# A change to a kernel

A Trainium2 kernel in raw Bass. Each change is traced through the code before it is run; then its result is given, and at the end why.

## The inputs

From the reference program:

~~~python
kernel_name = 'mk_early_fusion_d1_tok_img1024_r4_f0baee'
~~~

The reference program's inputs, by name, type and shape:

~~~text
x: float32 [4, 3, 96, 96]
txt: float32 [4, 512, 256]
L0_tok_W: float32 [768, 256]
L0_tok_b: float32 [256]
L0_tok_cls_token: float32 [1, 1, 256]
L0_tok_pos_emb: float32 [37, 256]
L0_attn_w_q: float32 [16, 64, 256]
L0_attn_w_k: float32 [16, 64, 256]
L0_attn_w_v: float32 [16, 64, 256]
L0_attn_w_o: float32 [1024, 256]
L0_ffn_kernel_router_DE: float32 [256, 8]
L0_ffn_kernel_gating_EDF: float32 [8, 256, 512]
L0_ffn_kernel_up_EDF: float32 [8, 256, 512]
L0_ffn_kernel_down_EFD: float32 [8, 512, 256]
~~~

## The kernel

This version passes the check below. Parts that the changes do not touch are left out, as marked.

~~~python
import math
from contextlib import ExitStack
import concourse.bass as bass
from concourse import mybir
F32 = mybir.dt.float32
F32R = mybir.dt.float32r
ALU = mybir.AluOpType
ACT = mybir.ActivationFunctionType
AX = mybir.AxisListType
B, CH, IMG, P = 4, 3, 96, 16
C = 256
CC = C // 128
# ... lines 13 to 16 left out
NT = 1 + TXT // 128
T = T0 + TXT
TP = 552
HT = TP // 2
H, D = 16, 64
HD = H * D
NPAIR = H // 2
E, F = 8, 512
FT = F // 128
WE = 2 * CC * F + FT * C
PIECES = [(k, min(k + 512, WE)) for k in range(0, WE, 512)]
# ... lines 28 to 30 left out
SIZE = [T0] + [128] * (NT - 1)
START = [0] + [T0 + 128 * i for i in range(NT - 1)]
SEEN = [START[i] + SIZE[i] for i in range(NT)]
# ... lines 34 to 41 left out
def chunk_tiles(c):
    lo, hi = CHUNKS[c]
    return [k for k, (at, _) in enumerate(DOWN) if lo <= at < hi]
# ... lines 45 to 53 left out
FIRST = STARTED[:len(TURNS) + 2] + [u for k, i in enumerate(DOWNWARD) for u in VALUES[2 * k:2 * k + 2] + [("S", 0, i)]]
ENDED = [("x2T", g) for g in range(len(TURNS))]
def turned_tokens(g):
    return START[TURNS[g][0]], START[TURNS[g][-1]] + SIZE[TURNS[g][-1]]
class Frame:
    def __init__(self, units, ready, free, hi, first_bank=0, held={}, values_apart=False):
        self.units, self.ready0, self.free0, self.hi0 = units, ready, free, hi
        self.banks, self.number, self.before, self.freed, self.hi = {}, {}, {}, {}, {}
        turn, count = first_bank, 0
        last = dict(held)
        for n, u in enumerate(units):
            if u[0] == "S":
                self.banks[u] = [0, 1, 2, 3] if u[2] == NT - 1 else [0, 1] if u[2] % 2 else [2, 3]
            elif u[0] in "QK":
                self.banks[u] = [0, 1] if u[0] == "Q" else [2, 3]
            elif values_apart and u[0] == "V":
                self.banks[u] = [4 + VALUES.index(u) % 4]
            else:
                self.banks[u] = [turn % 4]
# ... lines 73 to 76 left out
            self.before[u] = max([last.get(b, -free) for b in self.banks[u]])
            count += 2 if u[0] == "S" else 1
            self.freed[u] = count
            for b in self.banks[u]:
                last[b] = count - (len(self.banks[u]) == 4 and b < 2)
        self.n_ready, self.n_free, self.n_hi = len(units), count, len(self.hi)
        self.left = {b: n - count for b, n in last.items()}
    def is_ready(self, u):
        return self.ready0 + self.number[u]
# ... lines 86 to 89 left out
def batch_units(last):
    units = []
    for p in range(1, NPAIR):
# ... lines 93 to 95 left out
    units += [("O", i) for i in range(NT)]
    return units + ([] if last else VALUES[EARLY:]) + ENDED
def fusion_block_kernel(nc, x, txt, tok_w, tok_b, cls_token, pos_emb, w_q, w_k, w_v, w_o,
                        w_router, w_gate, w_up, w_down, out):
    ctx = ExitStack()
    with ctx:
        def sem(name):
            return ctx.enter_context(nc.semaphore(name))
        def keep(name, shape, dt=F32):
            return ctx.enter_context(nc.sbuf_tensor(name, shape, dt))
        acc = keep("acc", [128, B * (NT - 1), C])
        first = keep("first", [T0, B, C])
# ... lines 108 to 110 left out
        weights_a = keep("weights_a", [128, 3 * CC * HD], F32R)
        weights_b = keep("weights_b", [128, 3 * CC * HD], F32R)
        wehi, welo = ([w[:, s * WE:(s + 1) * WE] for s in range(2)] for w in (weights_a, weights_b))
        v_mem = keep("v_mem", [128, NT * HD])
        wraw = v_mem[:, 0:WE]
        we_raw_in, we_hi, we_lo = sem("we_raw_in"), sem("we_hi"), sem("we_lo")
        wr_in = sem("wr_in")
        work = ctx.enter_context(nc.psum_tensor("work", [128, 4, 512], F32))
        turned = [ctx.enter_context(nc.psum_tensor(f"turned{h}", [128, 512], F32)) for h in range(2)]
        y_text = ctx.enter_context(nc.psum_tensor("y_text", [128, 512], F32))
        y_first = ctx.enter_context(nc.psum_tensor("y_first", [128, 512], F32))
        banks = [work[:, k, :] for k in range(4)] + [turned[0], turned[1], y_text, y_first]
        def load_expert(sp, e):
            sp.dma_start(wraw[:, 0:CC * F].rearrange("p (c f) -> p c f", c=CC),
                         w_gate[e].rearrange("(c p) f -> p c f", p=128)).then_inc(we_raw_in, 16)
            sp.dma_start(wraw[:, CC * F:2 * CC * F].rearrange("p (c f) -> p c f", c=CC),
                         w_up[e].rearrange("(c p) f -> p c f", p=128)).then_inc(we_raw_in, 16)
            sp.dma_start(wraw[:, 2 * CC * F:].rearrange("p (f d) -> p f d", f=FT),
                         w_down[e].rearrange("(f p) d -> p f d", p=128)).then_inc(we_raw_in, 16)
        def split_upper(act, e, s, k):
            lo, hi = PIECES[k]
            act.wait_ge(we_raw_in, e * 48 + 48)
            nc.scalar.activation(wehi[s][:, lo:hi], wraw[:, lo:hi], ACT.Copy).then_inc(we_hi, 1)
        def split_lower(dve, e, s, k):
            lo, hi = PIECES[k]
            dve.wait_ge(we_hi, e * len(PIECES) + k + 1)
            nc.vector.tensor_tensor(welo[s][:, lo:hi], wraw[:, lo:hi], wehi[s][:, lo:hi].bitcast(F32),
                                    ALU.subtract).then_inc(we_lo, 1)
        with ExitStack() as one:
# ... lines 140 to 146 stand in the diff
            prob = sb("prob", [128, 2, 2, P_LEN])
            probT = sb("probT", [128, 2, 2, 512])
            probT0 = sb("probT0", [T0, 2, T0])
# ... lines 150 to 155 stand in the diff
            total = sb("total", [128, 2, NT, 2])
            share = sb("share", [128, 2, NT, 2])
            stats = sb("stats", [128, NT, 6])
            mean_var = sb("mean_var", [128, NT, 2])
            var_eps = sb("var_eps", [128, NT])
            rstd = sb("rstd", [128, NT])
            minus_half = sb("minus_half", [128, NT])
            pflat = prob[:, :, :, :].rearrange("p a h n -> p (a h n)")
# ... lines 164 to 169 stand in the diff
            COLS = 64 + T0
            px = x2T[0:2 * KP, :, :].rearrange("p a n -> p (a n)")[:, 0:2 * COLS * P].rearrange(
                "p (g s d) -> p g s d", g=2, d=P)
            w_in = [sem(f"w_in{m}") for m in range(3)]
            px_in = [sem(f"px_in{g}") for g in range(2)]
            px_shifted = [sem(f"px_shifted{g}") for g in range(2)]
            wo_in, tokw_in, extra_in, txt0_in, txt_in = (sem(n) for n in ("wo_in", "tokw_in", "extra_in", "txt0_in", "txt_in"))
            ident_made, mask_made, half_made = sem("ident_made"), sem("mask_made"), sem("half_made")
            px_zero = sem("px_zero")
            pads = sem("pads")
            w_turned, w_hi, w_lo = sem("w_turned"), sem("w_hi"), sem("w_lo")
            patch_ready, patch_done, extra_done = sem("patch_ready"), sem("patch_done"), sem("extra_done")
            unit_ready, unit_free = sem("unit_ready"), sem("unit_free")
            hi_done = sem("hi_done")
            stats_done, aggr_done, eps_done, rstd_done, xhat_done = (
                sem(n) for n in ("stats_done", "aggr_done", "eps_done", "rstd_done", "xhat_done"))
            h2_done = sem("h2_done")
            exp_done, share_done, norm_done, norm_dve_done = (
                sem(n) for n in ("exp_done", "share_done", "norm_done", "norm_dve_done"))
            turn_ready = [sem(f"turn_ready{h}") for h in range(2)]
# ... lines 190 to 195 stand in the diff
            one_batch = Frame(batch_units(False), 0, 0, 0, FIRST_BANK)
            held = {b: max(start.left[b], one_batch.left[b]) for b in range(4)}
            def frame_of(b, last):
                return Frame(batch_units(last), start.n_ready + b * one_batch.n_ready,
                             1 + start.n_free + b * one_batch.n_free, start.n_hi + b * one_batch.n_hi,
                             FIRST_BANK, held)
            def batches(eng, begin, body):
                begin(start)
# ... lines 204 to 208 left out
            with nc.Block() as block:
                W_UNITS = [(m, c, half) for m in range(3) for c in range(CC) for half in range(2)]
                @block.sync
                def _(sp):
                    def load_txt(b):
                        sp.dma_start(acc[:, b * (NT - 1):(b + 1) * (NT - 1), :], txt[b].rearrange(
                            "(r p) c -> p r c", p=128)).then_inc(txt_in if b else txt0_in, 16)
                    def load_images(g):
                        for side in range(2):
                            for ch in range(CH):
                                sp.dma_start(
# ... lines 220 to 222 left out
                    def shift_images(g):
                        sp.wait_ge(px_in[g], 16 * 2 * CH)
                        flat = px[:, g, :, :].rearrange("k s d -> k (s d)")
                        sp.dma_start(flat[KP:2 * KP, 0:COLS * P - DX], flat[0:KP, DX:COLS * P]).then_inc(px_shifted[g], 16)
                    def load_weights(m, w):
                        sp.dma_start(raw[m], w.rearrange("h d c -> (h d) c").rearrange(
                            "(r p) c -> p r c", p=128)).then_inc(w_in[m], 16)
                    load_weights(0, w_q)
                    for half in range(2):
                        for ch in range(CH):
                            row = half * KP + ch * P
                            sp.dma_start(tokw[row:row + P], tok_w.rearrange("(y x c) e -> c y x e", y=P, c=CH)[
                                ch][:, half * DX:half * DX + DX, :]).then_inc(tokw_in, 16)
                    sp.wait_ge(px_zero, 2)
                    load_images(0)
                    load_txt(0)
                    sp.dma_start(extra[:, 0, :], pos_emb).then_inc(extra_in, 16)
                    sp.dma_start(extra[0:1, 1, :], cls_token.rearrange("a b e -> (a b) e")).then_inc(extra_in, 16)
                    sp.dma_start(extra[1:T0, 1, :], tok_b.rearrange("(a e) -> a e", a=1).to_broadcast([NP, C])
                                 ).then_inc(extra_in, 16)
                    shift_images(0)
# ... lines 244 to 253 stand in the diff
                @block.gpsimd
                def _(pool):
                    nc.gpsimd.memset(ident[:, :], 1.0).then_inc(ident_made, 1)
                    pool.wait_ge(ident_made, 1)
                    nc.gpsimd.affine_select(out=ident[:, :], in_=ident[:, :], pattern=[[-1, 128]],
                                            compare_op=ALU.is_equal, fill=0.0, base=0,
                                            channel_multiplier=1).then_inc(ident_made, 1)
                    nc.gpsimd.memset(minus_half[:, :], -0.5).then_inc(half_made, 1)
                    nc.gpsimd.memset(mask[:, :], 0.0).then_inc(mask_made, 1)
                    pool.wait_ge(mask_made, 1)
                    nc.gpsimd.affine_select(out=mask[:, :], in_=mask[:, :], pattern=[[-1, TP + START[-1]]],
                                            compare_op=ALU.is_ge, fill=MASKED, base=START[-1],
# ... lines 266 to 271 left out
                    def norm(b, p):
                        for k, i in enumerate(DOWNWARD):
                            pool.wait_ge(share_done, (b * NPAIR + p) * NT + k + 1)
                            for h in [h for h in range(2) if (i, h) in BY_POOL]:
                                rows = prob[0:SIZE[i], p % 2, h, P_AT[i]:P_AT[i] + SEEN[i]]
                                nc.gpsimd.tensor_tensor(
                                    rows, rows, share[0:SIZE[i], p % 2, i, h:h + 1].to_broadcast(
                                        [SIZE[i], SEEN[i]]), ALU.mult).then_inc(norm_done, 1)
# ... lines 280 to 282 left out
                    def body(b, fr, last):
                        for p in range(NPAIR):
                            if p + 1 < NPAIR or not last:
                                norm(b, p + 1)
                            if p == NPAIR - 3 and not last:
# ... lines 288 to 291 left out
                def _(pe):
                    def patches(g):
                        pe.wait_ge(px_shifted[g], 16)
                        for d in range(DX):
                            mm = nc.tensor.matmul(turned[g][0:COLS, 0:C], px[:, g, :, d], tokw[:, d, :],
                                                  start=(d == 0), stop=(d == DX - 1))
                        mm.then_inc(patch_ready, 1)
                    def turn_weights(which):
                        for n, (m, c, half) in enumerate(W_UNITS):
# ... lines 301 to 306 left out
                            for r in range(4):
                                mm = nc.tensor.transpose(work[:, n % 4, r * 128:(r + 1) * 128],
                                                         raw[m][:, 4 * half + r, c * 128:(c + 1) * 128], ident[:, :])
                            mm.then_inc(w_turned, 1)
# ... lines 311 to 322 left out
                    def three(dst, a, m, first_, last_):
                        nc.tensor.matmul(dst, a[0], m[0], start=first_, stop=False)
                        nc.tensor.matmul(dst, a[0], m[1], start=False, stop=False)
                        return nc.tensor.matmul(dst, a[1], m[0], start=False, stop=last_)
                    def turn_x(fr, kind, n, groups=range(len(TURNS))):
                        for g in groups:
                            u, tiles = (kind, g), TURNS[g]
                            claim(fr, u)
                            for i in tiles:
# ... lines 332 to 334 left out
                                for c in range(CC):
                                    at = c * 256 + (i - tiles[0]) * 128
                                    mm = nc.tensor.transpose(work[:, fr.banks[u][0], at:at + SIZE[i]],
                                                             xhat[0:SIZE[i], i, c * 128:(c + 1) * 128],
                                                             ident[0:SIZE[i], 0:SIZE[i]])
                            mm.then_inc(unit_ready, 1)
                    def values(fr, units):
                        for u in units:
                            i, half = u[1:]
                            claim(fr, u, ("xT", next(g for g, tiles in enumerate(TURNS) if i in tiles)))
                            cols = slice(START[i], START[i] + SIZE[i])
                            n = slice(half * 512, half * 512 + 512)
                            for c in range(CC):
                                mm = three(banks[fr.banks[u][0]][0:SIZE[i], :], (xhi[:, c, cols], xlo[:, c, cols]),
                                           (whi[:, 2, c, n], wlo[:, 2, c, n]), c == 0, c == CC - 1)
                            mm.then_inc(unit_ready, 1)
                    def project(fr, kind, p):
# ... lines 352 to 355 left out
                        for s in range(2):
                            n = slice(s * HT, s * HT + HT)
                            for c in range(CC):
                                mm = three(work[:, fr.banks[u][s], 0:HT], (whi[:, m, c, rows], wlo[:, m, c, rows]),
                                           (xhi[:, c, n], xlo[:, c, n]), c == 0, c == CC - 1)
                        mm.then_inc(unit_ready, 1)
                    def scores(fr, p, i):
# ... lines 363 to 366 left out
                        cols = slice(START[i], START[i] + SIZE[i])
# ... lines 368 to 370 left out
                        for s, (lo, hi) in enumerate(parts):
                            for a, m in ((qk_hi, qk_hi), (qk_hi, qk_lo), (qk_lo, qk_hi)):
                                for h in range(2):
                                    rows = slice(64 * h, 64 * h + 64)
                                    bank = 2 * h + s if wide else fr.banks[u][h]
                                    mm = nc.tensor.matmul(work[0:SIZE[i], bank, 0:hi - lo],
                                                          a[rows, p % 2, 0, cols], m[rows, p % 2, 1, lo:hi],
                                                          start=(a is qk_hi and m is qk_hi), stop=(a is qk_lo))
                        mm.then_inc(unit_ready, 1)
                    def turn_p(b, p, j):
                        at_pair = b * NPAIR + p
                        for h in range(2):
                            pe.wait_ge(turn_done[h], 1 + at_pair * NTURN + j)
                            for i in reversed(range(max(j, 1), NT)):
# ... lines 385 to 391 left out
                                mm = nc.tensor.transpose(
                                    turned[h][0:SIZE[j], at:at + 128],
                                    prob[:, p % 2, h, P_AT[i] + START[j]:P_AT[i] + START[j] + SIZE[j]],
                                    ident[:, :])
                            mm.then_inc(turn_ready[h], 1)
                    def turn_first(b, p):
                        pe.wait_ge(y_done, 1 + b * NPAIR + p)
                        pe.wait_ge(norm_done, (b * NPAIR + p + 1) * len(BY_POOL))
                        pe.sem_inc(passed_pe, 1)
                        for h in range(2):
                            mm = nc.tensor.transpose(y_first[0:T0, 128 + 64 * h:128 + 64 * h + T0],
                                                     prob[0:T0, p % 2, h, 0:T0], ident[0:T0, 0:T0])
                        mm.then_inc(first0_ready, 1)
                    def weigh(b, p, j):
                        at_pair = b * NPAIR + p
                        if j == 0:
                            pe.wait_ge(y_done, 1 + at_pair)
                        at = START[max(j, 1)] - T0
# ... lines 410 to 413 left out
                        for h in range(2):
                            cols = slice(p * 128 + 64 * h, p * 128 + 64 * h + 64)
                            mm = nc.tensor.matmul(y_text[64 * h:64 * h + 64, at:512], v[0:SIZE[j], j, cols],
                                                  probT[0:SIZE[j], j % 2, h, 0:512 - at],
                                                  start=(j == 0), stop=(j == NT - 1))
                        mm.then_inc(pv_done, 1)
                    def weigh_first(b, p):
                        pe.wait_ge(first0_done, b * NPAIR + p + 1)
                        pe.sem_inc(passed_pe, 1)
                        for h in range(2):
                            cols = slice(p * 128 + 64 * h, p * 128 + 64 * h + 64)
                            mm = nc.tensor.matmul(y_first[64 * h:64 * h + 64, 0:T0], v[0:T0, 0, cols],
                                                  probT0[:, h, :], start=True, stop=True)
                        mm.then_inc(y_ready, 1)
                    def begin(fr):
                        for u in FIRST:
                            if u[0] == "xT":
                                pe.wait_ge(w_lo, len(W_UNITS) - 4 + fr.banks[u][0] + 1)
# ... lines 432 to 443 left out
                    def body(b, fr, last):
                        for p in range(NPAIR):
                            more = p + 1 < NPAIR or not last
                            nxt = (p + 1) % NPAIR
# ... lines 448 to 463 left out
                                    weigh(b, p, j + 1)
                                elif j + 2 > NT - 1:
                                    weigh(b, p, j)
                            weigh_first(b, p)
                            if p == NPAIR - 2 and not last:
                                turn_x(fr, "xT", norm_no(b, 0))
                        if not last:
                            values(fr, VALUES[:EARLY])
# ... lines 472 to 484 stand in the diff
                        turn_x(fr, "x2T", norm_no(b, 1, last))
                    batches(pe, begin, body)
                @block.scalar
                def _(act):
                    for n, (m, c, half) in enumerate(W_UNITS):
                        act.wait_ge(w_turned, n + 1)
                        nc.scalar.activation(whi[:, m, c, half * 512:(half + 1) * 512], work[:, n % 4, :], ACT.Copy,
                                             scale=Q_SCALE if m == 0 else 1.0).then_inc(w_hi, 1)
                    act.sem_inc(turn_done[0], 1)
                    act.sem_inc(y_done, 1)
                    def upper(fr, u, dst, src):
                        act.wait_ge(unit_ready, fr.is_ready(u))
                        nc.scalar.activation(dst, src, ACT.Copy).then_inc(hi_done, 1)
                    def upper_x(fr, groups=range(len(TURNS))):
                        for g in groups:
                            u = ("xT", g)
                            lo, hi = turned_tokens(g)
                            upper(fr, u, xhi[:, :, lo:hi],
                                  work[:, fr.banks[u][0], :].rearrange("p (c n) -> p c n", c=CC)[:, :, 0:hi - lo])
                    def upper_qk(fr, kind, p):
                        u = (kind, p)
                        upper(fr, u, qk_hi[:, p % 2, "QK".index(kind), :].rearrange("p (s n) -> p s n", s=2),
                              work[:, fr.banks[u][0]:fr.banks[u][0] + 2, 0:HT])
                    def expo(fr, p, i):
                        for h in range(2):
                            act.wait_ge(unit_free, fr.is_free(("S", p, i)) - 1 + h)
                            rows = prob[0:SIZE[i], p % 2, h, P_AT[i]:P_AT[i] + SEEN[i]]
                            nc.scalar.activation(rows, rows, ACT.Exp, scale=-1.0, bias=low[0:SIZE[i], p % 2, i, h:h + 1],
                                                 accum_out=total[0:SIZE[i], p % 2, i, h:h + 1]).then_inc(exp_done, 1)
                    def take_turned(b, p, j):
                        at_pair = b * NPAIR + p
                        act.wait_ge(turn_ready[0], at_pair * NTURN + j + 1)
                        act.wait_ge(pv_done, 1 + at_pair * NT + j - 1)
                        w = 512 - (START[max(j, 1)] - T0)
                        nc.scalar.activation(probT[0:SIZE[j], j % 2, 0, 0:w], turned[0][0:SIZE[j], 0:w],
                                             ACT.Copy).then_inc(turn_done[0], 1)
                    def take_first(b, p):
                        act.wait_ge(first0_ready, b * NPAIR + p + 1)
                        nc.scalar.activation(probT0[:, :, :], y_first[0:T0, 128:256].rearrange(
                            "p (h n) -> p h n", h=2)[:, :, 0:T0], ACT.Copy).then_inc(first0_done, 1)
                    def take_y(b, p):
                        act.wait_ge(y_ready, b * NPAIR + p + 1)
                        nc.scalar.activation(yT[:, p, 0:T0], y_first[:, 0:T0], ACT.Copy)
                        nc.scalar.activation(yT[:, p, T0:T], y_text[:, :], ACT.Copy).then_inc(y_done, 1)
                    def begin(fr):
                        for u in FIRST:
                            if u[0] == "xT":
                                upper_x(fr, [u[1]])
                            elif u[0] == "S":
# ... lines 534 to 539 stand in the diff
                            nxt = (p + 1) % NPAIR
                            if p:
                                take_y(b, p - 1)
                            if more and nxt:
                                upper_qk(fr, "Q", nxt)
                            take_turned(b, p, 0)
                            if more and nxt == 0:
                                upper_qk(fr, "Q", nxt)
                            if more:
                                upper_qk(fr, "K", nxt)
                            take_turned(b, p, 1)
                            take_first(b, p)
                            for j in range(NT):
                                if j + 2 < NT:
                                    take_turned(b, p, j + 2)
                                if more:
                                    expo(fr, nxt, NT - 1 - j)
# ... lines 557 to 565 stand in the diff
                    nc.vector.memset(px[:, :, 0:1, :], 0.0).then_inc(px_zero, 1)
                    nc.vector.memset(px[:, :, T0:65, :], 0.0).then_inc(px_zero, 1)
                    for t in (xhi, xlo):
                        nc.vector.memset(t[:, :, T:TP].bitcast(F32), 0.0).then_inc(pads, 1)
                    nc.vector.memset(var_eps[:, :], 1.0).then_inc(pads, 1)
                    def lower_weights(which):
                        for n, (m, c, half) in enumerate(W_UNITS):
                            if m != which:
# ... lines 574 to 577 left out
                            nc.vector.scalar_tensor_tensor(
                                out=dst, in0=work[:, n % 4, :], scalar=Q_SCALE if m == 0 else 1.0,
                                in1=top, op0=ALU.mult, op1=ALU.subtract).then_inc(w_lo, 1)
                    def add_patches(g):
                        dve.wait_ge(patch_ready, g + 1)
                        for side in range(2):
                            at = 64 * side
                            nc.vector.tensor_tensor(first[:, 2 * g + side, :], turned[g][at:at + T0, 0:C],
# ... lines 586 to 592 left out
                    def stats_of(b, i):
                        nc.vector.bn_stats(stats[0:SIZE[i], i, :], h_tile(b, i)).then_inc(stats_done, 1)
                    def mean_of_all(n):
                        dve.wait_ge(stats_done, (n + 1) * NT)
                        dve.sem_inc(passed_dve, 1)
                        for i in range(NT):
                            nc.vector.bn_aggr(mean_var[0:SIZE[i], i, :], stats[0:SIZE[i], i, :]).then_inc(aggr_done, 1)
# ... lines 600 to 603 left out
                    def xhat_of_all(b, n):
                        dve.wait_ge(rstd_done, n + 1)
                        for i in range(NT):
                            nc.vector.tensor_scalar(xhat[0:SIZE[i], i, :], h_tile(b, i), mean_var[0:SIZE[i], i, 0:1],
                                                    rstd[0:SIZE[i], i:i + 1], ALU.subtract, ALU.mult
                                                    ).then_inc(xhat_done, 1)
                    def lower(fr, u, dst, src, top):
                        dve.wait_ge(hi_done, fr.is_hi(u))
                        nc.vector.tensor_tensor(dst, src, top, ALU.subtract).then_inc(unit_free, 1)
                    def lower_x(fr, groups=range(len(TURNS))):
                        for g in groups:
                            u = ("xT", g)
                            lo, hi = turned_tokens(g)
                            lower(fr, u, xlo[:, :, lo:hi],
                                  work[:, fr.banks[u][0], :].rearrange("p (c n) -> p c n", c=CC)[:, :, 0:hi - lo],
                                  xhi[:, :, lo:hi].bitcast(F32))
                    def lower_qk(fr, kind, p):
                        u = (kind, p)
                        k = "QK".index(kind)
                        lower(fr, u, qk_lo[:, p % 2, k, :].rearrange("p (s n) -> p s n", s=2),
                              work[:, fr.banks[u][0]:fr.banks[u][0] + 2, 0:HT],
                              qk_hi[:, p % 2, k, :].bitcast(F32).rearrange("p (s n) -> p s n", s=2))
                    def take_values(fr, units):
                        for u in units:
                            i, half = u[1:]
                            dve.wait_ge(unit_ready, fr.is_ready(u))
                            nc.vector.tensor_copy(v[0:SIZE[i], i, half * 512:half * 512 + 512],
                                                  banks[fr.banks[u][0]][0:SIZE[i], :]).then_inc(unit_free, 1)
                    def masked(fr, p, i):
                        u = ("S", p, i)
                        dve.wait_ge(unit_ready, fr.is_ready(u))
                        dve.sem_inc(passed_dve, 1)
                        for h in range(2):
                            rows = slice(0, SIZE[i])
                            at = START[-1] - START[i]
                            if i == NT - 1:
                                src = work[rows, 2 * h:2 * h + 2, 0:HT]
                                dst = prob[rows, p % 2, h, P_AT[i]:P_AT[i] + TP].rearrange("p (s n) -> p s n", s=2)
                                m = mask[rows, 0:TP].rearrange("p (s n) -> p s n", s=2)
                            else:
                                src = work[rows, fr.banks[u][h], 0:SEEN[i]]
# ... lines 645 to 648 left out
                    def shares(b, p, i):
                        dve.wait_ge(exp_done, (b * NPAIR + p) * NS + 2 * DOWNWARD.index(i) + 2)
                        nc.vector.reciprocal(share[0:SIZE[i], p % 2, i, :],
                                             total[0:SIZE[i], p % 2, i, :]).then_inc(share_done, 1)
                    def norm_one(b, p):
                        i, h = BY_DVE
                        rows = prob[0:SIZE[i], p % 2, h, P_AT[i]:P_AT[i] + SEEN[i]]
                        dve.wait_ge(share_done, (b * NPAIR + p) * NT + DOWNWARD.index(i) + 1)
                        nc.vector.tensor_scalar(rows, rows, share[0:SIZE[i], p % 2, i, h:h + 1], None,
                                                ALU.mult).then_inc(norm_dve_done, 1)
                    def take_turned(b, p, j):
                        at_pair = b * NPAIR + p
                        dve.wait_ge(turn_ready[1], at_pair * NTURN + j + 1)
                        dve.wait_ge(pv_done, 1 + at_pair * NT + j - 1)
                        w = 512 - (START[max(j, 1)] - T0)
                        nc.vector.tensor_copy(probT[0:SIZE[j], j % 2, 1, 0:w],
                                              turned[1][0:SIZE[j], 0:w]).then_inc(turn_done[1], 1)
                    def begin(fr):
# ... lines 667 to 681 left out
                        for u in FIRST:
# ... lines 683 to 689 left out
                                i = u[2]
                                if i == NT - 1:
                                    dve.wait_ge(mask_made, 2)
                                masked(fr, 0, i)
                                if i < NT - 1:
                                    shares(0, 0, i + 1)
                                if i == BY_DVE[0] - 1:
                                    norm_one(0, 0)
# ... lines 698 to 703 stand in the diff
                        for p in range(NPAIR):
                            more = p + 1 < NPAIR or not last
                            nxt = (p + 1) % NPAIR
                            if more and nxt:
                                lower_qk(fr, "Q", nxt)
                            take_turned(b, p, 0)
                            if more and nxt == 0:
                                lower_qk(fr, "Q", nxt)
# ... lines 712 to 716 left out
                            if p == NPAIR - 3 and not last:
                                mean_of_all(norm_no(b, 0))
                            if p == NPAIR - 2 and not last:
# ... lines 720 to 726 left out
                                    shares(b, p + 1, NT - 1 - j)
                            if more:
                                shares(b, p + 1, 2)
                                norm_one(b, p + 1)
                                shares(b, p + 1, 1)
                            if more:
                                shares(b, p + 1, 0)
                            if p == NPAIR - 2 and not last:
# ... lines 735 to 751 stand in the diff
                            take_values(fr, VALUES[EARLY:EARLY + 2])
                        xhat_of_all(b, n)
                        if not last:
                            take_values(fr, VALUES[EARLY + 2:])
                        for g in range(len(TURNS)):
                            u = ("x2T", g)
                            lo, hi = turned_tokens(g)
                            dve.wait_ge(unit_ready, fr.is_ready(u))
                            src = work[:, fr.banks[u][0], :].rearrange("p (c n) -> p c n", c=CC)[:, :, 0:hi - lo]
# ... lines 761 to 766 left out
        with ExitStack() as two:
            def sb(name, shape, dt=F32):
                return two.enter_context(nc.sbuf_tensor(name, shape, dt))
            x2hi = sb("x2hi", [128, CC, NTOK], F32R)
            x2lo = sb("x2lo", [128, CC, NTOK], F32R)
            fhi = sb("fhi", [128, 2, FT, 512], F32R)
            flo = sb("flo", [128, 2, FT, 512], F32R)
            silu = sb("silu", [128, 2, 512])
            fuse = sb("fuse", [128, 2, 512])
            mixed = sb("mixed", [128, 2, C])
            logitT = sb("logitT", [E, NTOK])
            logit = sb("logit", [128, ND, E])
            pr = sb("pr", [128, ND, E])
            eq = sb("eq", [128, ND, E])
            ahead = sb("ahead", [128, E])
            euler = sb("euler", [128, ND])
            one_hot = sb("one_hot", [128, 2, ND, E])
            gatew = sb("gatew", [128, ND, E])
            wcol = sb("wcol", [128, 2, ND])
            r1 = sb("r1", [128, 8, ND])
            moved = sem("moved")
            x2_hi, x2_lo = sem("x2_hi"), sem("x2_lo")
            l_ready, l_done, l_zero, lt_ready, lt_done = (
                sem(n) for n in ("l_ready", "l_done", "l_zero", "lt_ready", "lt_done"))
            step = sem("step")
            ahead_made, x2_lo_rest = sem("ahead_made"), sem("x2_lo_rest")
            power_asked, power_given = sem("power_asked"), sem("power_given")
            exp_asked, exp_given = sem("exp_asked"), sem("exp_given")
            gu_ready, silu_done, fuse_done, fhi_done, flo_done = (
                sem(n) for n in ("gu_ready", "silu_done", "fuse_done", "fhi_done", "flo_done"))
            down_ready, down_done = sem("down_ready"), sem("down_done")
            wcol_done, stored = sem("wcol_done"), sem("stored")
# ... lines 799 to 807 left out
            with nc.Block() as block:
                def part(buf, s, what, *at):
                    if what == "down":
                        f = at[0]
                        o = 2 * CC * F + f * C
                        return buf[s][:, o:o + C]
# ... lines 814 to 817 left out
                def _(sp):
                    for b in range(B):
                        dst = mixed[T0 * b:T0 * (b + 1), 0, :] if b < 3 else mixed[0:T0, 1, :]
                        sp.dma_start(dst, first[:, b, :]).then_inc(moved, 16)
                    with sp.Fori(0, E - 1) as e:
                        sp.wait_ge(we_lo, (e + 1) * len(PIECES))
                        load_expert(sp, e + 1)
                    last = (E - 1) * ND
                    order = [k for c in range(NC) for k in chunk_tiles(c)]
                    for n, k in enumerate(order):
                        sp.wait_ge(down_done, DOWN_AHEAD + last + n + 1)
                        if k < B * (NT - 1):
                            b, i = k // (NT - 1), k % (NT - 1)
                            sp.dma_start(out[b, T0 + 128 * i:T0 + 128 * i + 128, :], acc[:, k, :]).then_inc(stored, 16)
                        elif k == B * (NT - 1):
                            for b in range(3):
                                sp.dma_start(out[b, 0:T0, :], mixed[T0 * b:T0 * (b + 1), 0, :]).then_inc(stored, 16)
                        else:
                            sp.dma_start(out[3, 0:T0, :], mixed[0:T0, 1, :]).then_inc(stored, 16)
                    sp.wait_ge(stored, 16 * (B * (NT - 1) + B))
# ... lines 838 to 847 left out
                def _(pool):
# ... lines 849 to 852 left out
                    for n in range(CC, len(SPLITS)):
                        c, lo, hi = SPLITS[n]
                        pool.wait_ge(x2_hi, n + 1)
                        nc.gpsimd.tensor_tensor(x2lo[:, c, lo:hi], x2T[:, c, lo:hi], x2hi[:, c, lo:hi].bitcast(F32),
                                                ALU.subtract).then_inc(x2_lo_rest, 1)
# ... lines 858 to 861 left out
                def _(pe):
                    pe.sem_inc(down_ready, 1)
                    def logits(n):
# ... lines 865 to 867 left out
                        for c in range(CC):
                            mm = nc.tensor.matmul(dbanks[2 + n % 2][0:E, 0:hi - lo], wr[:, c, :], x2T[:, c, lo:hi],
                                                  start=(c == 0), stop=(c == CC - 1))
                        mm.then_inc(lt_ready, 1)
                    def gate_up(e, s, c, f):
# ... lines 873 to 876 left out
                        for w, what in enumerate(("gate", "up")):
                            dst = work[:, bank + w, 0:hi - lo]
                            for k in range(CC):
# ... lines 880 to 883 left out
                                mm = nc.tensor.matmul(dst, wl, xh, start=False, stop=(k == CC - 1))
                        mm.then_inc(gu_ready, 1)
                    def down(e, s, c, t):
# ... lines 887 to 892 left out
                        dst = dbanks[(s * ND + n) % 4][0:rows, 0:C]
                        for f in range(FT):
# ... lines 895 to 898 left out
                            mm = nc.tensor.matmul(dst, fl, dh, start=False, stop=(f == FT - 1))
                        mm.then_inc(down_ready, 1)
                    def body(e, s, last):
                        for c, before in STEPS:
# ... lines 903 to 907 left out
                            if c == NC:
                                pe.wait_ge(we_lo, (e + 2) * len(PIECES))
# ... lines 910 to 918 left out
                    pe.wait_ge(we_lo, len(PIECES))
                    pe.wait_ge(x2_lo, CC)
                    for f in range(FT):
# ... lines 922 to 925 left out
                        elif f == 1:
                            pe.wait_ge(lt_done, NC)
                            for k, (at, rows) in enumerate(DOWN):
                                mm = nc.tensor.transpose(turned[0][0:rows, k * E:k * E + E], logitT[:, at:at + rows],
                                                         ident[0:E, 0:E])
                            mm.then_inc(l_ready, 1)
# ... lines 932 to 935 left out
                def _(act):
                    def upper_x2(n):
                        c, lo, hi = SPLITS[n]
                        nc.scalar.activation(x2hi[:, c, lo:hi], x2T[:, c, lo:hi], ACT.Copy).then_inc(x2_hi, 1)
                    def gate(e, s, c, f):
# ... lines 941 to 943 left out
                        nc.scalar.activation(silu[:, n % 2, 0:w], work[:, 2 * (n % 2), 0:w],
                                             ACT.Silu).then_inc(silu_done, 1)
                    def upper(e, s, c, f):
# ... lines 947 to 949 left out
                        nc.scalar.activation(fhi[:, (s * NC + c) % 2, f, 0:w], fuse[:, n % 2, 0:w],
                                             ACT.Copy).then_inc(fhi_done, 1)
                    def body(e, s, last):
                        for c, before in STEPS:
# ... lines 954 to 957 left out
                            for f in range(FT):
# ... lines 959 to 964 left out
                                if c < 4 and f % 2 and not last:
                                    split_upper(act, e + 1, 1 - s, 2 * (c - 1) + f // 2)
                    def take_logits(n):
                        lo, hi = CHUNKS[n]
                        act.wait_ge(lt_ready, n + 1)
                        nc.scalar.activation(logitT[:, lo:hi], dbanks[2 + n % 2][0:E, 0:hi - lo], ACT.Copy).then_inc(lt_done, 1)
# ... lines 971 to 984 left out
                def _(dve):
                    dve.sem_inc(fuse_done, GU_AHEAD)
                    dve.sem_inc(down_done, DOWN_AHEAD)
                    def lower_x2(n):
                        c, lo, hi = SPLITS[n]
                        dve.wait_ge(x2_hi, n + 1)
                        nc.vector.tensor_tensor(x2lo[:, c, lo:hi], x2T[:, c, lo:hi], x2hi[:, c, lo:hi].bitcast(F32),
                                                ALU.subtract).then_inc(x2_lo, 1)
                    def fused(e, s, c, f):
# ... lines 994 to 998 left out
                        nc.vector.tensor_tensor(fuse[:, n % 2, 0:w], work[:, 2 * (n % 2) + 1, 0:w],
                                                silu[:, n % 2, 0:w], ALU.mult).then_inc(fuse_done, 1)
                    def lower(e, s, c, f):
# ... lines 1002 to 1005 left out
                        nc.vector.tensor_tensor(flo[:, fs, f, 0:w], fuse[:, n % 2, 0:w],
                                                fhi[:, fs, f, 0:w].bitcast(F32), ALU.subtract).then_inc(flo_done, 1)
                    def add(e, s, c, t):
# ... lines 1009 to 1013 left out
                        nc.vector.scalar_tensor_tensor(out=dst, in0=dbanks[(s * ND + n) % 4][0:rows, 0:C],
                                                       scalar=wcol[0:rows, s, k:k + 1], in1=dst,
                                                       op0=ALU.mult, op1=ALU.add).then_inc(down_done, 1)
                    def body(e, s, last):
# ... lines 1018 to 1020 left out
                        for c, before in STEPS:
# ... lines 1022 to 1028 left out
                            for f in range(FT):
# ... lines 1030 to 1034 left out
                                if c < 4 and f % 2 and not last:
                                    split_lower(dve, e + 1, 1 - s, 2 * (c - 1) + f // 2)
# ... lines 1037 to 1047 left out
                    def ask_exp():
                        link(nc.vector.tensor_reduce(r1[:, 0, :], logit[:, :, :], AX.X, ALU.max))
                        nc.vector.tensor_tensor(pr[:, :, :], logit[:, :, :], spread(r1[:, 0, :]),
                                                ALU.subtract).then_inc(exp_asked, 1)
# ... lines 1052 to 1065 left out
                    def second_expert():
# ... lines 1067 to 1069 left out
                        nc.vector.tensor_tensor(r1[:, 2, :], r1[:, 4, :], r1[:, 1, :], ALU.subtract).then_inc(power_asked, 1)
# ... lines 1071 to 1104 left out
def kernel(**inputs):
# ... lines 1106 to 1114 left out
    args.append(nc.dram_tensor("out", (B, T, C), F32, kind="ExternalOutput").ap())
# ... lines 1116 to 1118 left out
~~~

## The check

Each version is built for the chip and then run in the instruction-level simulator with its race detector on. The run must end, and the outputs must be finite and agree with the reference within bounds. A version can fail by a data race, a semaphore race, a deadlock, NaN or inf, wrong values, a read of memory that it has not written, or a refusal by the build. The simulator fills memory that was never written with NaN and refuses most reads of bytes that still belong to an earlier tile.

## Change 1, to the kernel above

~~~diff
--- before.py
+++ after.py
@@ -140,7 +140,8 @@
             def sb(name, shape, dt=F32):
                 return one.enter_context(nc.sbuf_tensor(name, shape, dt))
             whi, wlo = (w[:, :].rearrange("p (m c n) -> p m c n", m=3, c=CC) for w in (weights_a, weights_b))
-            wo = sb("wo", [128, NPAIR, C])
+            wohi = sb("wohi", [128, NPAIR * C], F32R)
+            wolo = sb("wolo", [128, NPAIR * C], F32R)
             xhi = sb("xhi", [128, CC, TP], F32R)
             xlo = sb("xlo", [128, CC, TP], F32R)
             v = v_mem[:, :].rearrange("p (t n) -> p t n", t=NT)
@@ -150,6 +151,8 @@
             yT = sb("yT", [128, NPAIR, TP])
             qk_hi = sb("qk_hi", [128, 2, 2, TP], F32R)
             qk_lo = sb("qk_lo", [128, 2, 2, TP], F32R)
+            yhi, ylo = ([q[:, :, :, :].rearrange("p a b n -> p (a b n)")[:, k * HD:(k + 1) * HD].rearrange(
+                "p (a n) -> p a n", a=NPAIR) for k in range(2)] for q in (qk_hi, qk_lo))
             xhat = sb("xhat", [128, NT, C])
             mask = sb("mask", [128, TP + START[-1]])
             low = sb("low", [128, 2, NT, 2])
@@ -164,6 +167,7 @@
             raw = [pflat[:, 0:8 * C].rearrange("p (r c) -> p r c", r=8),
                    pflat[:, 8 * C:16 * C].rearrange("p (r c) -> p r c", r=8),
                    yT[:, :, :].rearrange("p a n -> p (a n)")[:, 0:8 * C].rearrange("p (r c) -> p r c", r=8)]
+            wo_raw = yT[:, :, :].rearrange("p a n -> p (a n)")[:, 8 * C:16 * C]
             extra = pflat[0:T0, 16 * C:18 * C].rearrange("p (a c) -> p a c", a=2)
             KP, DX = CH * P, P // 2
             tokw = v[0:2 * KP, :, :].rearrange("p a n -> p (a n)")[:, 0:DX * C].rearrange("p (d e) -> p d e", d=DX)
@@ -190,6 +194,7 @@
             turn_done = [sem(f"turn_done{h}") for h in range(2)]
             pv_done, y_ready, y_done = sem("pv_done"), sem("y_ready"), sem("y_done")
             passed_dve, passed_pe = sem("passed_dve"), sem("passed_pe")
+            wo_hi, wo_lo, yhi_done, ylo_done = (sem(n) for n in ("wo_hi", "wo_lo", "yhi_done", "ylo_done"))
             first0_ready, first0_done = sem("first0_ready"), sem("first0_done")
             start = Frame(FIRST, 0, 1, 0, values_apart=True)
             FIRST_BANK = (4 - len([u for u in batch_units(False) if u[0] not in "QKS"])) % 4
@@ -244,10 +249,11 @@
                     load_weights(1, w_k)
                     load_images(1)
                     load_weights(2, w_v)
+                    sp.dma_start(wo_raw.rearrange("p (r c) -> p r c", c=C), w_o.rearrange("(r p) c -> p r c", p=128)
+                                 ).then_inc(wo_in, 16)
                     shift_images(1)
                     for b in range(1, B):
                         load_txt(b)
-                    sp.dma_start(wo[:, :, :], w_o.rearrange("(r p) c -> p r c", p=128)).then_inc(wo_in, 16)
                     sp.dma_start(wr[:, :, :], w_router.rearrange("(c p) e -> p c e", p=128)).then_inc(wr_in, 16)
                     sp.wait_ge(y_ready, B * NPAIR)
                     load_expert(sp, 0)
@@ -472,13 +478,14 @@
                         for i in range(NT):
                             u = ("O", i)
                             claim(fr, u)
-                            pe.wait_ge(y_done, 1 + (b + 1) * NPAIR)
+                            pe.wait_ge(ylo_done, b * NT + i + 1)
                             if i == 0:
-                                pe.wait_ge(wo_in, 16)
+                                pe.wait_ge(wo_lo, NPAIR * C // 512)
                             for p in range(NPAIR):
-                                mm = nc.tensor.matmul(work[0:SIZE[i], fr.banks[u][0], 0:C],
-                                                      yT[:, p, START[i]:START[i] + SIZE[i]], wo[:, p, :],
-                                                      start=(p == 0), stop=(p == NPAIR - 1))
+                                mm = three(work[0:SIZE[i], fr.banks[u][0], 0:C],
+                                           (yhi[i % 2][:, p, 0:SIZE[i]], ylo[i % 2][:, p, 0:SIZE[i]]),
+                                           (wohi[:, p * C:(p + 1) * C], wolo[:, p * C:(p + 1) * C]),
+                                           p == 0, p == NPAIR - 1)
                             mm.then_inc(unit_ready, 1)
                         if not last:
                             values(fr, VALUES[EARLY:])
@@ -534,6 +541,10 @@
                                 expo(fr, 0, u[2])
                             elif u[0] != "V":
                                 upper_qk(fr, u[0], 0)
+                        act.wait_ge(wo_in, 16)
+                        for k in range(0, NPAIR * C, 512):
+                            nc.scalar.activation(wohi[:, k:k + 512], wo_raw[:, k:k + 512], ACT.Copy).then_inc(wo_hi, 1)
+                        act.wait_ge(wo_lo, NPAIR * C // 512)
                     def body(b, fr, last):
                         for p in range(NPAIR):
                             more = p + 1 < NPAIR or not last
@@ -557,9 +568,15 @@
                             if p == NPAIR - 2 and not last:
                                 upper_x(fr)
                         take_y(b, NPAIR - 1)
-                        if last:
-                            for k in range(len(PIECES)):
-                                split_upper(act, 0, 0, k)
+                        act.wait_ge(y_done, 1 + (b + 1) * NPAIR)
+                        for i in range(NT):
+                            if i >= 2:
+                                act.wait_ge(unit_ready, fr.is_ready(("O", i - 2)))
+                            nc.scalar.activation(yhi[i % 2][:, :, 0:SIZE[i]], yT[:, :, START[i]:START[i] + SIZE[i]],
+                                                 ACT.Copy).then_inc(yhi_done, 1)
+                            if last and i >= 2:
+                                for k in range(2 * i - 4, 2 * i - 2):
+                                    split_upper(act, 0, 0, k)
                     batches(act, begin, body)
                 @block.vector
                 def _(dve):
@@ -698,6 +715,10 @@
                             else:
                                 lower_qk(fr, u[0], 0)
                         shares(0, 0, 0)
+                        for n, k in enumerate(range(0, NPAIR * C, 512)):
+                            dve.wait_ge(wo_hi, n + 1)
+                            nc.vector.tensor_tensor(wolo[:, k:k + 512], wo_raw[:, k:k + 512],
+                                                    wohi[:, k:k + 512].bitcast(F32), ALU.subtract).then_inc(wo_lo, 1)
                         dve.wait_ge(patch_done, B)
                         dve.wait_ge(txt_in, 16 * (B - 1))
                     def body(b, fr, last):
@@ -735,17 +756,26 @@
                                 lower_x(fr)
                         if not last:
                             take_values(fr, VALUES[:EARLY])
+                        def lower_y(i):
+                            dve.wait_ge(yhi_done, b * NT + i + 1)
+                            nc.vector.tensor_tensor(ylo[i % 2][:, :, 0:SIZE[i]], yT[:, :, START[i]:START[i] + SIZE[i]],
+                                                    yhi[i % 2][:, :, 0:SIZE[i]].bitcast(F32), ALU.subtract
+                                                    ).then_inc(ylo_done, 1)
+                        lower_y(0)
+                        lower_y(1)
                         for i in range(NT):
                             u = ("O", i)
                             dve.wait_ge(unit_ready, fr.is_ready(u))
                             nc.vector.tensor_tensor(h_tile(b, i), work[0:SIZE[i], fr.banks[u][0], 0:C], h_tile(b, i),
                                                     ALU.add).then_inc(unit_free, 1)
-                            if last:
-                                for k in range(2 * i, min(2 * i + 2, len(PIECES))):
-                                    split_lower(dve, 0, 0, k)
                             dve.wait_ge(unit_free, fr.is_free(u))
                             dve.sem_inc(passed_dve, 1)
                             stats_of(b, i)
+                            if i + 2 < NT:
+                                lower_y(i + 2)
+                                if last:
+                                    for k in range(2 * i, 2 * i + 2):
+                                        split_lower(dve, 0, 0, k)
                         n = norm_no(b, 1, last)
                         mean_of_all(n)
                         if not last:
~~~

### Trace

1. Hunks in order.
 - SBUF: `wo` goes; `wohi`, `wolo`, each [128, 2048] F32R, come.
 - `yhi`, `ylo`: two [128, 8, 128] slots each, views of `qk_hi` and `qk_lo`.
 - `wo_raw`: view of `yT`, flat columns 2048 to 4096.
 - Four semaphores: `wo_hi`, `wo_lo`, `yhi_done`, `ylo_done`.
 - SP: the `w_o` load moves earlier and targets `wo_raw`.
 - PE: the O units use `three`, waiting on `ylo_done` and `wo_lo`.
 - ACT begin: splits wo; ACT body end: five `yhi` copies, with `split_upper` interleaved when last.
 - DVE begin: makes `wolo`; DVE body: `lower_y`, with `split_lower` moved.

2. Constants. The 512-wide text gives NT = 5. T0 = 37, T = 549, TP = 552, SIZE = 37, 128, 128, 128, 128. WE = 2·2·512 + 4·256 = 3072, so there are 6 pieces. NPAIR·C = 2048, four pieces of 512.

3. Does the space still fit? Growth is 8192 B per partition.
 - Kept tiles: acc 16384, first 4096, weights 49152, v_mem 20480, and lines 108 to 110 (taken as x2T 17568, ident 512, wr 64). That is 108256.
 - Scope one: wohi and wolo 16384, xhi and xlo 8832, prob about 23488 (P_LEN about 1468), probT 8192, probT0 296, yT 17664, qk 17664, xhat 5120, mask 3892, small ones about 480. That is 102012.
 - The total is 210268 B. The Trainium skill gives about 208 KiB usable, leaving about 2.5 KB. P_LEN and three tiles are on left-out lines, so this fits as far as the print shows.

4. Views: `qk_hi` flattens to 2·2·552 = 2208 columns; slots are 0..1024 and 1024..2048, inside it. `wo_raw` ends at 4096 of yT's 4416 and starts where `raw[2]` ends (8·C = 2048). The DMA shapes are both [128, 8, 256].

5. Who writes wo before it is read? SP increments `wo_in` to 16; ACT waits `wo_in` 16, writes four pieces with `wo_hi` 1..4; DVE waits n+1 and subtracts, `wo_lo` 1..4; PE waits `wo_lo` 4 before O0. Could `take_y` overwrite `wo_raw` while DVE still reads it? The first `take_y` is in body 0 at p = 1, and ACT's begin ends in `act.wait_ge(wo_lo, NPAIR * C // 512)`. Closed.

6. Can begin lock up? DVE reaches the wo pieces after `shares(0, 0, 0)`, which needs all ten exponentials of pair 0. ACT issues those inside its FIRST loop, before `wo_in`. DVE then needs only `wo_hi`. The `w_o` DMA stands behind `load_weights(2, w_v)` and before `shift_images(1)`, with no new wait on SP. No cycle.

7. Are the qk bytes free when yhi is written? At p = 7 of a body that is not last, nxt = 0: ACT and DVE write Q and K of the next batch's pair 0 into parity 0, columns 0..1104. PE scores read them. ACT then runs `expo(fr, nxt, NT - 1 - j)` for j = 0..4, each after `unit_free` for that S; DVE's `masked` produced that after `unit_ready`, which rides on the last score matmul. So all five score units of pair 0 are finished before ACT writes `yhi`. DVE itself met each `unit_ready` before writing `ylo`. Parity 1 held pair 7, scored at p = 6. In the last body only pair 7's scores matter, also from p = 6. DVE's `lower_qk` reads of `qk_hi` precede those scores. No live data is overwritten.

8. Is yhi overwritten too soon by the next batch? The next write is `upper_qk(fr, "Q", 1)` at p = 0, into parity 1 (1104..2208), over `yhi[1]`. It waits `unit_ready` for a unit numbered after all O units; matmuls complete in program order by the Trainium skill's TensorE page, so the O reads are done. DVE's reads of yhi come before `ylo_done`, which PE waited on, so they are ordered through the same chain. `qk_lo` follows through `hi_done`.

9. Slot reuse inside O. ACT at i = 2 waits `unit_ready` of ("O", 0), so `yhi[0]` has been read by PE, and by DVE before that. At i = 4 it waits O2. DVE calls `lower_y(i + 2)` after `unit_ready` of ("O", i), so `ylo[i % 2]` is released. PE waits `b * NT + i + 1`: 1 to 5 for b = 0, 16 to 20 for b = 3. DVE's `yhi_done` values are the same, and each semaphore has one incrementing engine.

10. Is yT complete for its readers? ACT waits `1 + (b + 1) * NPAIR`, that is 9 for b = 0, reached by the second copy of `take_y(b, 7)`; the first copy is ahead on a queue the Trainium skill calls strict FIFO. DVE reads after `yhi_done`. The next writer is `take_y(b+1, 0)`, behind `y_ready` from PE, which had waited for all `ylo_done`. The removed PE wait on `y_done` is thus carried by `ylo_done`.

11. Does the O stage lock up? DVE does `lower_y(0)`, `lower_y(1)` after the early values; PE issues those values before O, so they come first on both. ACT gives yhi 0 and 1 without waiting for O. Then O0 → DVE add, while ACT's yhi 2 waits O0 only; `lower_y(2)` → O2. The middle trip: O1 → yhi 3 → `lower_y(3)` → O3. Last: O2 → yhi 4 → `lower_y(4)` → O4. O4's bank is that of O0, freed by DVE's first add. DVE never waits on ACT for something ACT holds behind a later DVE action.

12. The last body's pieces. ACT splits 0,1 after yhi 2, then 2,3 and 4,5; DVE lowers 0,1 at i = 0, 2,3 at i = 1, 4,5 at i = 2. At i = 0, DVE waits `we_hi` 2; ACT reaches it after yhi 2, needing O0 and `we_raw_in` 48. SP's `load_expert` waits only `y_ready` 32, already given before O. All six pieces are covered. `weights_a` columns 0..3072 hold Q and K weights, last projected for pair 7 at p = 6, so nothing reads them.

13. Operand legality. `three` gets F32R pairs: stationary [128, 37 or 128], moving [128, 256], out in one bank; 37-wide F32R stationary also arises in `values`. `start` is set only at p = 0's first matmul, `stop` only at p = 7's third. Both DVE inputs start at partition 0, so no quadrant differs. yhi columns 37..128 of tile 0 are neither written nor read for i = 0; i = 2 writes all 128 before use.

14. Values: hi·hi + hi·lo + lo·hi over eight pairs gives the same product as yT·wo within split precision; tile i and its START slice agree on ACT, DVE and PE.

15. Weighing. The riskiest access is `yhi` written over `qk_hi` when the next batch's pair 0 has just been projected; the `unit_free` wait in `expo` for all five tiles closes it. The remaining uncertainty is the SBUF margin of under 3 KiB, with some sizes on left-out lines. No fault is found, and the forecast is a pass.

Verdict before the run: it passes the check (chance of passing: 85 in 100).

### Result

The version passed the check.

## Why change 1 passed

A near version deadlocked:

~~~text
DeadlockException: Deadlock detected!
simulate(): machine quiescent with 50 timeline(s) still parked — deadlock:
  core 0 I-3643: parked on SemWait { wait: SyncWait { sync_type: semaphore, id: 152, ant_name: Some("ylo_done"), wait_mode: sem_ge_imm, wait_value: Some(18), wait_reg: None }, receive_overhead_ns: 29 }
  core 0 I-3660: parked on Device
~~~

From that version to this one:

~~~diff
--- before.py
+++ after.py
@@ -575,7 +575,7 @@
                             nc.scalar.activation(yhi[i % 2][:, :, 0:SIZE[i]], yT[:, :, START[i]:START[i] + SIZE[i]],
                                                  ACT.Copy).then_inc(yhi_done, 1)
-                        if last:
-                            for k in range(len(PIECES)):
-                                split_upper(act, 0, 0, k)
+                            if last and i >= 2:
+                                for k in range(2 * i - 4, 2 * i - 2):
+                                    split_upper(act, 0, 0, k)
                     batches(act, begin, body)
                 @block.vector
@@ -769,7 +769,4 @@
                             nc.vector.tensor_tensor(h_tile(b, i), work[0:SIZE[i], fr.banks[u][0], 0:C], h_tile(b, i),
                                                     ALU.add).then_inc(unit_free, 1)
-                            if last:
-                                for k in range(2 * i, min(2 * i + 2, len(PIECES))):
-                                    split_lower(dve, 0, 0, k)
                             dve.wait_ge(unit_free, fr.is_free(u))
                             dve.sem_inc(passed_dve, 1)
@@ -777,4 +774,7 @@
                             if i + 2 < NT:
                                 lower_y(i + 2)
+                                if last:
+                                    for k in range(2 * i, 2 * i + 2):
+                                        split_lower(dve, 0, 0, k)
                         n = norm_no(b, 1, last)
                         mean_of_all(n)
~~~

The fragile place is the last batch, where ACT and DVE carry both the y split and the first expert's weight split. PE cannot start O2 until `ylo_done` reaches 15 + 2 + 1 = 18, the value in the near version's message.

There, DVE at i = 0 ran `split_lower(dve, 0, 0, k)` for pieces 0 and 1 before `lower_y(2)`, so it waited for `we_hi` 1. ACT ran every `split_upper` only after its loop, and its i = 4 copy waits for `unit_ready` of ("O", 2). So PE waited on DVE, DVE on ACT and ACT on PE. The message names only PE's side; DVE's and ACT's parked waits are read from the code, and what I-3660 is the message does not say.

Now ACT issues pieces `2 * i - 4` and the next inside the loop: 0 and 1 after yhi 2, which needs only O0. DVE calls `lower_y(i + 2)` before its pieces, so O2's input no longer stands behind them. At i = 1 and i = 2 DVE's pieces need yhi 3 and yhi 4, which need O1 and O2, and DVE has already met those `unit_ready` values.

The rule, which the deadlock bears out: a wait in an engine's stream blocks the work written after it there.

On a chip. No chip run of this version is shown, and a pass in the simulator leaves that open.

The trace in hindsight. The forecast was right. Steps 11 and 12 decided it: step 11 follows O0 → yhi 2 → `lower_y(2)` → O2 to the last tile, and step 12 gives the order of the weight pieces on both engines, though it names the O unit needed (O0) for the first pair only. These are the lines that differ from the deadlocked version. Step 3 rested on sizes from left-out lines (x2T, ident, wr, P_LEN); the pass settles that the build found space, though not the exact margin. Step 11's bank for O4 also leans on partly unprinted bank numbering, and the run showed no hang there. Steps 7 to 10 close the reuse of the qk and yT bytes by printed waits.

To carry over. When a per-tile handshake between engines is given a second job in the same streams, list each engine's waits in order for the first and last tiles, and check that no wait stands ahead of the work that its producer needs.
